# Re-timed group-wise transposes, support products and row normalisation in the first layer's streaming loop, with an extra ordering wait in the last layer's combine

A Trainium2 kernel in raw Bass, reviewed for correctness before it was run.

## The reference

~~~python
import numpy as np
import jax
import jax.numpy as jnp
def _softmax(x, axis=-1):
    return jax.nn.softmax(x, axis=axis)
def _gelu(x):
    return jax.nn.gelu(x, approximate=True)
def _silu(x):
    return jax.nn.silu(x)
def _sigmoid(x):
    return jax.nn.sigmoid(x)
def _layernorm(x, axis=-1, eps=1e-05):
    m = jnp.mean(x, axis=axis, keepdims=True)
    v = jnp.var(x, axis=axis, keepdims=True)
    return (x - m) / jnp.sqrt(v + eps)
def _scatter_add(tgt, idx, src, axis=0):
    return tgt.at[idx].add(src)
def _segment_sum(src, seg, n):
    return jax.ops.segment_sum(src, seg, n)
kernel_name = 'mk_adj_resnorm_d4_adj_r2_82d9f9'
def setup_inputs(seed: int=0):
    np.random.seed(seed)
    _w = jnp.asarray
    def _rec_inputs():
        import jax
        import jax.numpy as jnp
        _gk = jax.random.key(seed)
        x = -9.806e-05 + 1 * jax.random.normal(jax.random.fold_in(_gk, 1), (4096, 64), jnp.float32)
        _w = (1.0 + jnp.arange(4096, dtype=jnp.float32)) ** (-0.5)
        _w = _w / _w.mean()
        _pij = jnp.clip(0.000488281 * _w[:, None] * _w[None, :], 0.0, 1.0)
        _a = jax.random.uniform(jax.random.fold_in(_gk, 2), (4096, 4096)) < _pij
        _af = _a.astype(jnp.float32)
        adj = _af
        return (x, adj)
    x, adj = _rec_inputs()
    def _L0_gnn_setup():
        import jax, jax.numpy as jnp
        import numpy as np
        N, D_IN, D_OUT = (4096, 64, 64)
        MAX_NEIGH = 100
        DECAY = 0.5
        key = jax.random.key(seed)
        k1, k2, k3, k4 = jax.random.split(key, 4)
        stdv = 1.0 / np.sqrt(D_OUT)
        inputs = {'input': jax.random.normal(k1, (N, D_IN), dtype=jnp.float32), 'adj': jax.random.randint(k2, (N, N), 0, 2).astype(jnp.float32), 'weight': jax.random.uniform(k3, (D_IN, D_OUT), minval=-stdv, maxval=stdv, dtype=jnp.float32), 'bias': jax.random.uniform(k4, (D_OUT,), minval=-stdv, maxval=stdv, dtype=jnp.float32)}
        return inputs
    _L0_gnn_all = _L0_gnn_setup()
    _L0_gnn_in = {k: v for k, v in _L0_gnn_all.items() if k in ('weight', 'bias')}
    del _L0_gnn_all
    def _L1_gnn_setup():
        import jax, jax.numpy as jnp
        import numpy as np
        N, D = (6144, 64)
        def _ggc(x, adj, W, wih, whh, bih, bhh):
            m = adj @ (x @ W)
            gi = m @ wih.T + bih
            gh = x @ whh.T + bhh
            i_r, i_z, i_n = jnp.split(gi, 3, axis=-1)
            h_r, h_z, h_n = jnp.split(gh, 3, axis=-1)
            r = jax.nn.sigmoid(i_r + h_r)
            z = jax.nn.sigmoid(i_z + h_z)
            n = jnp.tanh(i_n + r * h_n)
            return (1.0 - z) * n + z * x
        key = jax.random.key(seed)
        ks = jax.random.split(key, 8)
        s = 1.0 / np.sqrt(D)
        return {'x': jax.random.normal(ks[0], (N, D), jnp.float32), 'adj': jax.random.uniform(ks[1], (N, N), jnp.float32), 'W1': jax.random.normal(ks[2], (D, D), jnp.float32) * s, 'wih1': jax.random.normal(ks[3], (3 * D, D), jnp.float32) * s, 'whh1': jax.random.normal(ks[4], (3 * D, D), jnp.float32) * s, 'bih1': jnp.zeros((3 * D,), jnp.float32), 'bhh1': jnp.zeros((3 * D,), jnp.float32), 'W2': jax.random.normal(ks[5], (D, D), jnp.float32) * s, 'wih2': jax.random.normal(ks[6], (3 * D, D), jnp.float32) * s, 'whh2': jax.random.normal(ks[7], (3 * D, D), jnp.float32) * s, 'bih2': jnp.zeros((3 * D,), jnp.float32), 'bhh2': jnp.zeros((3 * D,), jnp.float32)}
    _L1_gnn_all = _L1_gnn_setup()
    _L1_gnn_in = {k: v for k, v in _L1_gnn_all.items() if k in ('W1', 'wih1', 'whh1', 'bih1', 'bhh1', 'W2', 'wih2', 'whh2', 'bih2', 'bhh2')}
    del _L1_gnn_all
    def _L2_gnn_setup():
        import jax, jax.numpy as jnp
        import numpy as np
        N = 8192
        IN_C = 64
        OUT_C = 64
        key = jax.random.key(seed)
        k1, k2, k3 = jax.random.split(key, 3)
        g_data = jax.random.normal(k1, (N, IN_C), dtype=jnp.float32)
        g_adj = jax.random.uniform(k2, (N, N), dtype=jnp.float32)
        bound = 1.44 * np.sqrt(6.0 / (IN_C + OUT_C))
        W = jax.random.uniform(k3, (IN_C, OUT_C), dtype=jnp.float32, minval=-bound, maxval=bound)
        return {'g_data': g_data, 'g_adj': g_adj, 'W': W}
    _L2_gnn_all = _L2_gnn_setup()
    _L2_gnn_in = {k: v for k, v in _L2_gnn_all.items() if k in ('W',)}
    del _L2_gnn_all
    def _L3_gnn_setup():
        import jax, jax.numpy as jnp
        import numpy as np
        N = 8192
        F_IN = 64
        F_OUT = 64
        key = jax.random.key(seed)
        k1, k2, k3 = jax.random.split(key, 3)
        features = jax.random.normal(k1, (N, F_IN), dtype=jnp.float32)
        adj = jax.random.uniform(k2, (N, N), dtype=jnp.float32)
        W = jax.random.normal(k3, (F_OUT, 2 * F_IN), dtype=jnp.float32)
        return {'features': features, 'adj': adj, 'W': W}
    _L3_gnn_all = _L3_gnn_setup()
    _L3_gnn_in = {k: v for k, v in _L3_gnn_all.items() if k in ('W',)}
    del _L3_gnn_all
    return {'x': x, 'adj': adj, 'L0_gnn_weight': _L0_gnn_in['weight'], 'L0_gnn_bias': _L0_gnn_in['bias'], 'L1_gnn_W1': _L1_gnn_in['W1'], 'L1_gnn_wih1': _L1_gnn_in['wih1'], 'L1_gnn_whh1': _L1_gnn_in['whh1'], 'L1_gnn_bih1': _L1_gnn_in['bih1'], 'L1_gnn_bhh1': _L1_gnn_in['bhh1'], 'L1_gnn_W2': _L1_gnn_in['W2'], 'L1_gnn_wih2': _L1_gnn_in['wih2'], 'L1_gnn_whh2': _L1_gnn_in['whh2'], 'L1_gnn_bih2': _L1_gnn_in['bih2'], 'L1_gnn_bhh2': _L1_gnn_in['bhh2'], 'L2_gnn_W': _L2_gnn_in['W'], 'L3_gnn_W': _L3_gnn_in['W']}
def reference(x, adj, L0_gnn_weight, L0_gnn_bias, L1_gnn_W1, L1_gnn_wih1, L1_gnn_whh1, L1_gnn_bih1, L1_gnn_bhh1, L1_gnn_W2, L1_gnn_wih2, L1_gnn_whh2, L1_gnn_bih2, L1_gnn_bhh2, L2_gnn_W, L3_gnn_W):
    import jax
    import jax.numpy as jnp
    def _L0_gnn_ref(input, adj, weight, bias):
        import jax, jax.numpy as jnp
        import numpy as np
        N, D_IN, D_OUT = (4096, 64, 64)
        MAX_NEIGH = 100
        DECAY = 0.5
        support = input @ weight
        mask = (adj != 0).astype(support.dtype)
        rank = jnp.cumsum(mask, axis=1)
        deg = rank[:, -1:]
        k = jnp.minimum(deg, float(MAX_NEIGH))
        pos = rank - (deg - k)
        w = mask * jnp.where(pos > 0, DECAY ** (k - pos), 0.0)
        out = w @ support + bias
        return out
    def _L1_gnn_ref(x, adj, W1, wih1, whh1, bih1, bhh1, W2, wih2, whh2, bih2, bhh2):
        import jax, jax.numpy as jnp
        import numpy as np
        N, D = (6144, 64)
        def _ggc(x, adj, W, wih, whh, bih, bhh):
            m = adj @ (x @ W)
            gi = m @ wih.T + bih
            gh = x @ whh.T + bhh
            i_r, i_z, i_n = jnp.split(gi, 3, axis=-1)
            h_r, h_z, h_n = jnp.split(gh, 3, axis=-1)
            r = jax.nn.sigmoid(i_r + h_r)
            z = jax.nn.sigmoid(i_z + h_z)
            n = jnp.tanh(i_n + r * h_n)
            return (1.0 - z) * n + z * x
        h = jax.nn.relu(_ggc(x, adj, W1, wih1, whh1, bih1, bhh1))
        return jax.nn.relu(_ggc(h, adj, W2, wih2, whh2, bih2, bhh2))
    def _L2_gnn_ref(g_data, g_adj, W):
        import jax, jax.numpy as jnp
        import numpy as np
        N = 8192
        IN_C = 64
        OUT_C = 64
        n = g_adj.shape[0]
        a = g_adj + jnp.eye(n, dtype=g_adj.dtype)
        deg = a.sum(axis=1)
        dinv = jnp.where(deg > 0, deg ** (-0.5), 0.0)
        a_norm = dinv[:, None] * a * dinv[None, :]
        out = a_norm @ g_data
        out = out @ W
        return out
    def _L3_gnn_ref(features, adj, W):
        import jax, jax.numpy as jnp
        import numpy as np
        N = 8192
        F_IN = 64
        F_OUT = 64
        neigh = jnp.matmul(adj, features)
        deg = jnp.sum(adj, axis=1, keepdims=True) + 1.0
        neigh = neigh / deg
        data = jnp.concatenate([features, neigh], axis=-1)
        return jnp.matmul(data, W.T)
    x = _layernorm(x + _L0_gnn_ref(x, adj, L0_gnn_weight, L0_gnn_bias), axis=-1)
    x = _layernorm(x + _L1_gnn_ref(x, adj, L1_gnn_W1, L1_gnn_wih1, L1_gnn_whh1, L1_gnn_bih1, L1_gnn_bhh1, L1_gnn_W2, L1_gnn_wih2, L1_gnn_whh2, L1_gnn_bih2, L1_gnn_bhh2), axis=-1)
    x = _layernorm(x + _L2_gnn_ref(x, adj, L2_gnn_W), axis=-1)
    x = _layernorm(x + _L3_gnn_ref(x, adj, L3_gnn_W), axis=-1)
    return x
_drawn_inputs = setup_inputs
def setup_inputs(seed=0):
    import zlib
    import numpy as np
    out = dict(_drawn_inputs(seed))
    spreads = {'L1_gnn_bih1': (0.0, 0.445),
     'L1_gnn_bhh1': (0.0, 0.8),
     'L1_gnn_bih2': (0.0, 0.1),
     'L1_gnn_bhh2': (0.0, 0.468)}
    factors = {}
    for name, (base, spread) in spreads.items():
        noise = np.random.default_rng([zlib.crc32(name.encode()), seed]).standard_normal(out[name].shape)
        drawn = base * np.exp(spread * noise) if base else spread * noise
        out[name] = jnp.asarray(drawn.astype(out[name].dtype))
    for name, factor in factors.items():
        out[name] = (out[name] * factor).astype(out[name].dtype)
    return out
~~~

## The kernel before

This version deadlocked:

~~~text
DeadlockException: Deadlock detected!
simulate(): machine quiescent with 25 timeline(s) still parked — deadlock:
  core 0 I-1001: parked on DeviceAcquire { device: Engine { engine: DVE, component: WAIT_STAGE }, role: OTHER, parts: DeviceParts { mask: 65535, mode: 0 } }
  core 0 I-1003: parked on DeviceAcquire { device: Engine { engine: DVE, component: WAIT_STAGE }, role: OTHER, parts: DeviceParts { mask: 65535, mode: 0 } }
  core 0 I-1005: parked on DeviceAcquire { device: Engine { engine: DVE, component: WAIT_STAGE }, role: OTHER, parts: DeviceParts { mask: 65535, mode: 0 } }
  core 0 I-1007: parked on DeviceAcquire { device: Engine { engine: DVE, component: WAIT_STAGE }, role: OTHER, parts: DeviceParts { mask: 65535, mode: 0 } }
  core 0 I-1009: parked on DeviceAcquire { device: Engine { engine: DVE, component: WAIT_STAGE }, role: OTHER, parts: DeviceParts { mask: 65535, mode: 0 } }
  core 0 I-1011: parked on DeviceAcquire { device: Engine { engine: DVE, component: WAIT_STAGE }, role: OTHER, parts: DeviceParts { mask: 65535, mode: 0 } }
  core 0 I-164: parked on SemWait { wait: SyncWait { sync_type: semaphore, id: 142, ant_name: Some("var_ready"), wait_mode: sem_ge_imm, wait_value: Some(2), wait_reg: None }, receive_overhead_ns: 35 }
  core 0 I-166: parked on DeviceAcquire { device: Engine { engine: Pool, component: WAIT_STAGE }, role: OTHER, parts: DeviceParts { mask: 65535, mode: 0 } }
[cut]
~~~

~~~python
from contextlib import ExitStack
import concourse.bass as bass
from concourse import mybir
N, D = 4096, 64
P = 128
JB = N // P
GC = 512
G = N // GC
B = GC // P
Q = G // 2
JP = JB // 2
NLOAD = 16
MAX_NEIGH = 100
STEP = 128
KEEP = 127 * STEP
CUT = KEEP - MAX_NEIGH * STEP
SCALE = 256.0
EPS = 1e-5
LAYERS = 5
COMBINE_AT, TURN_AT = 6, 28
ALU = mybir.AluOpType
ACT = mybir.ActivationFunctionType
AX = mybir.AxisListType.X
F32, F16, BF16 = mybir.dt.float32, mybir.dt.float16, mybir.dt.bfloat16
FP8, I16 = mybir.dt.float8e4, mybir.dt.int16
LN_OPS = 8
def build(nc, a):
    with ExitStack() as ctx:
        def sb(name, shape, dt=F32):
            return ctx.enter_context(nc.sbuf_tensor(name, shape, dt))
        def ps(name, shape):
            return ctx.enter_context(nc.psum_tensor(name, shape, F32))
        def sem(name):
            return ctx.enter_context(nc.semaphore(name))
        adjT = sb("adjT", [P, Q, JB, 2 * GC], FP8)
        xT = sb("xT", [D + 2, N])
        xrow = sb("xrow", [P, JB, D])
        hrow = sb("hrow", [P, JB, D])
        S = [sb(f"S{i}", [P, JB, 2 * D], F16) for i in range(2)]
        wgt = sb("wgt", [P, 2, 2, GC], I16)
        yT = sb("yT", [P, 2, GC])
        rz = sb("rz", [P, B, 2 * D])
        nn = sb("nn", [P, B, D])
        t1 = sb("t1", [P, B, D])
        t2 = sb("t2", [P, B, D])
        z = sb("z", [P, B, D])
        zc = sb("zc", [P, B, D])
        sq = sb("sq", [P, B, D])
        stat = sb("stat", [P, 4, B])
        rstd = sb("rstd", [P, B])
        mhalf = sb("mhalf", [P, JB])
        degrow = sb("degrow", [1, 2, GC])
        deg1 = sb("deg1", [P, JB])
        rdeg = sb("rdeg", [P, JB])
        dinv = sb("dinv", [P, JB])
        dinvS = sb("dinvS", [P, JB])
        consts = sb("consts", [P, 3 * P + D])
        tri = sb("tri", [P, P], BF16)
        fix = sb("fix", [P, P], BF16)
        eye8 = sb("eye8", [P, P], FP8)
        w_y = sb("w_y", [P, 2 * 3 * D + 2 * D])
        w_s = sb("w_s", [D, 3 * D])
        w_h = sb("w_h", [D + 2, 2, 4 * D])
        w_a = sb("w_a", [D, D])
        bias0 = sb("bias0", [P, D])
        one = sb("one", [1, 1])
        cutb = sb("cutb", [P, 1])
        identity = consts[:, 2 * P:3 * P]
        merge0 = consts[:, 3 * P:3 * P + D]
        V = [ps(f"V{c}", [P, GC]) for c in range(2)]
        Y = [ps(f"Y{c}", [P, GC]) for c in range(2)]
        gates = ps("gates", [P, B, 4 * D])
        turn = ps("turn", [P, GC])
        sup = ps("sup", [P, B, 2 * D])
        degcol = sup[:, :, D:D + G]
        rowsum = [gates[:, 2 * c, :].rearrange("p (b d) -> p b d", d=D) for c in range(2)]
        load = [sem(f"load{i}") for i in range(NLOAD)]
        small_in = sem("small_in")
        wh_zero = sem("wh_zero")
        wh_in = sem("wh_in")
        xT_in = sem("xT_in")
        const_ready = sem("const_ready")
        bias_added = sem("bias_added")
        v_done = [sem(f"v_done{c}") for c in range(2)]
        w_ready = [sem(f"w_ready{c}") for c in range(2)]
        v_total = [sem(f"v_total{c}") for c in range(2)]
        deg_ready = [sem(f"deg_ready{c}") for c in range(2)]
        degcol_done = sem("degcol_done")
        deg_step = sem("deg_step")
        dinv_pow = sem("dinv_pow")
        dinv_ready = sem("dinv_ready")
        y_done = sem("y_done")
        y_out = sem("y_out")
        combined = sem("combined")
        comb_read = sem("comb_read")
        rz_ready = sem("rz_ready")
        n_in = sem("n_in")
        n_ready = sem("n_ready")
        chain = sem("chain")
        var_ready = sem("var_ready")
        rstd_ready = sem("rstd_ready")
        rows_ready = sem("rows_ready")
        turned = sem("turned")
        xT_ready = sem("xT_ready")
        sup_done = sem("sup_done")
        hi_ready = sem("hi_ready")
        t_ready = sem("t_ready")
        s_ready = sem("s_ready")
        stored = sem("stored")
        def adj_tile(q, jb, c):
            return adjT[:, q, jb, c * GC:(c + 1) * GC]
        TURNS = {0: 0, 1: G, 3: 2 * G}
        SUPS = {-1: 0, 0: G, 1: 2 * G}
        SPLITS = {-1: 0, 0: G, 1: 2 * G, 2: 3 * G, 3: 4 * G}
        NSMALL = 11
        block = ctx.enter_context(nc.Block())
        @block.sync
        def _(sp):
            sp.dma_start(xT[0:D, :], a["xT"]).then_inc(xT_in, 16)
            sp.dma_start(consts[:, :], a["consts"]).then_inc(small_in, 16)
            for i, name in enumerate(("w0", "W1", "W2")):
                sp.dma_start(w_s[:, i * D:(i + 1) * D], a[name]).then_inc(small_in, 16)
            sp.dma_start(xrow[:, :, :], a["xrow"]).then_inc(small_in, 16)
            sp.dma_start(bias0[:, :], a["bias"].to_broadcast([P, D])).then_inc(small_in, 16)
            for half in range(2):
                rows = slice(half * D, (half + 1) * D)
                sp.dma_start(w_y[rows, 0:3 * D], a["wih1T"]).then_inc(small_in, 16)
                sp.dma_start(w_y[rows, 3 * D:6 * D], a["wih2T"]).then_inc(small_in, 16)
                sp.dma_start(w_y[rows, 6 * D:7 * D], a["L2W"]).then_inc(small_in, 16)
                sp.dma_start(w_y[rows, 7 * D:8 * D], a["L3WT"][D:2 * D, :]).then_inc(small_in, 16)
            sp.dma_start(w_a[:, :], a["L3WT"][0:D, :]).then_inc(small_in, 16)
            sp.wait_ge(wh_zero, 2)
            for l in range(2):
                sp.dma_start(w_h[0:D, l, 0:2 * D], a[f"whh{l + 1}T"][:, 0:2 * D]).then_inc(wh_in, 16)
                sp.dma_start(w_h[0:D, l, 3 * D:4 * D], a[f"whh{l + 1}T"][:, 2 * D:3 * D]).then_inc(wh_in, 16)
                sp.dma_start(w_h[D:D + 1, l, 0:3 * D], a[f"bih{l + 1}"]).then_inc(wh_in, 16)
                sp.dma_start(w_h[D + 1:D + 2, l, 0:2 * D], a[f"bhh{l + 1}"][:, 0:2 * D]).then_inc(wh_in, 16)
                sp.dma_start(w_h[D + 1:D + 2, l, 3 * D:4 * D], a[f"bhh{l + 1}"][:, 2 * D:3 * D]).then_inc(wh_in, 16)
            for g in range(G):
                sp.wait_ge(rows_ready, 4 * G + g + 1)
                sp.dma_start(a["out"][g], xrow[:, g * B:(g + 1) * B, :]).then_inc(stored, 16)
            sp.wait_ge(stored, 16 * G)
        @block.gpsimd
        def _(pool):
            def rsqrt_rows(e):
                pool.wait_ge(var_ready, e + 1)
                nc.gpsimd.tensor_tensor(rstd[:, :], stat[:, 3, :], mhalf[:, 0:B], ALU.pow).then_inc(rstd_ready, 1)
            for q in range(Q):
                for n in range(JP):
                    i = q * JP + n
                    if i >= NLOAD:
                        pool.wait_ge(load[i % NLOAD], 16 * (i // NLOAD))
                    jp = JP - 1 - n
                    pool.dma_start(adjT[:, q, 2 * jp:2 * jp + 2, :], a["adjT"][q, jp]).then_inc(load[i % NLOAD], 16)
                    if i == 1:
                        pool.wait_ge(small_in, 16 * (6 + 9))
                        nc.gpsimd.tensor_tensor(xrow[:, :, :], xrow[:, :, :],
                                                bias0[:, None, :].to_broadcast([P, JB, D]), ALU.add).then_inc(bias_added, 1)
                    if i == 2:
                        pool.wait_ge(const_ready, 5)
                    if q >= 1 and n == 13:
                        rsqrt_rows(2 * q - 2)
                    if q >= 2 and n == 5:
                        rsqrt_rows(2 * q - 3)
            rsqrt_rows(2 * Q - 3)
            rsqrt_rows(2 * Q - 2)
            rsqrt_rows(2 * Q - 1)
            pool.wait_ge(deg_step, 1)
            nc.gpsimd.tensor_tensor(dinv[:, :], deg1[:, :], mhalf[:, :], ALU.pow).then_inc(dinv_pow, 1)
            for e in range(G, 4 * G):
                rsqrt_rows(e)
        @block.scalar
        def _(act):
            def take_y(e):
                act.wait_ge(y_done, e + 1)
                if not isinstance(e, int) or e >= 2:
                    act.wait_ge(combined, e - 1)
                nc.scalar.activation(yT[:, e % 2, :], Y[e % 2][:, :], ACT.Copy).then_inc(y_out, 1)
            def take_xT(layer, g):
                act.wait_ge(turned, TURNS[layer] + g + 1)
                nc.scalar.activation(xT[0:D, g * GC:(g + 1) * GC], turn[0:D, :], ACT.Copy).then_inc(xT_ready, 1)
            def hi_of_support(layer, g):
                act.wait_ge(sup_done, SUPS[layer] + (G - g if layer < 0 else g + 1))
                nc.scalar.activation(S[(layer + 1) % 2][:, g * B:(g + 1) * B, 0:D], sup[:, :, 0:D], ACT.Copy)\
                    .then_inc(hi_ready, 1)
            def hi_of_rows(layer, g):
                act.wait_ge(t_ready, (layer - 2) * G + g + 1)
                nc.scalar.activation(S[(layer + 1) % 2][:, g * B:(g + 1) * B, 0:D], t1[:, :, :], ACT.Copy)\
                    .then_inc(hi_ready, 1)
            for g in range(G - 1, -1, -1):
                hi_of_support(-1, g)
            for q in range(Q):
                for t in range(JB):
                    act.wait_ge(v_done[0], q * JB + t + 1)
                    nc.scalar.activation(wgt[:, 0, t % 2, :], V[0][:, :], ACT.Relu, bias=cutb[:, 0:1])\
                        .then_inc(w_ready[0], 1)
                    if q >= 1:
                        if t == 0:
                            take_y(2 * q - 2)
                            take_y(2 * q - 1)
                        if t == 12:
                            take_xT(0, 2 * q - 2)
                        if t == 14:
                            hi_of_support(0, 2 * q - 2)
                        if t == 26:
                            take_xT(0, 2 * q - 1)
                        if t == 28:
                            hi_of_support(0, 2 * q - 1)
                act.wait_ge(v_total[0], q + 1)
                if q >= 1:
                    act.wait_ge(degcol_done, q)
                nc.scalar.activation(degrow[:, 0, :], V[0][0:1, :], ACT.Copy).then_inc(deg_ready[0], 1)
            for e in (G - 2, G - 1):
                take_y(e)
            for e in (G - 2, G - 1):
                take_xT(0, e)
                hi_of_support(0, e)
            for layer in range(1, LAYERS):
                for g in range(G):
                    e = layer * G + g
                    take_y(e)
                    if layer in (1, 2):
                        act.wait_ge(combined, e + 1)
                        nc.scalar.activation(rz[:, :, :], gates[:, :, 0:2 * D], ACT.Sigmoid).then_inc(rz_ready, 1)
                        act.wait_ge(n_in, e - G + 1)
                        nc.scalar.activation(nn[:, :, :], t2[:, :, :], ACT.Tanh).then_inc(n_ready, 1)
                    if layer == 1:
                        take_xT(1, g)
                        hi_of_support(1, g)
                    if layer == 2:
                        hi_of_rows(2, g)
                    if layer == 3:
                        hi_of_rows(3, g)
                        take_xT(3, g)
        @block.vector
        def _(dve):
            steps = [0]
            def did(ins):
                steps[0] += 1
                ins.then_inc(chain, 1)
            def after():
                dve.wait_ge(chain, steps[0])
            def norm_step(k, e, dst):
                if k < 7:
                    after()
                if k == 0:
                    did(nc.vector.tensor_reduce(stat[:, 0, :], z[:, :, :], AX, ALU.add))
                if k == 1:
                    did(nc.vector.tensor_scalar(stat[:, 1, :], stat[:, 0, :], -1.0 / D, None, ALU.mult))
                if k == 2:
                    did(nc.vector.tensor_tensor(zc[:, :, :], z[:, :, :],
                                                stat[:, 1, :, None].to_broadcast([P, B, D]), ALU.add))
                if k == 3:
                    did(nc.vector.tensor_tensor(sq[:, :, :], zc[:, :, :], zc[:, :, :], ALU.mult))
                if k == 4:
                    did(nc.vector.tensor_reduce(stat[:, 2, :], sq[:, :, :], AX, ALU.add))
                if k == 5:
                    nc.vector.tensor_scalar(stat[:, 3, :], stat[:, 2, :], 1.0 / D, EPS, ALU.mult, ALU.add)\
                        .then_inc(var_ready, 1)
                if k == 6:
                    pass
                if k == 7:
                    dve.wait_ge(rstd_ready, e + 1)
                    nc.vector.tensor_tensor(dst, zc[:, :, :], rstd[:, :, None].to_broadcast([P, B, D]), ALU.mult)\
                        .then_inc(rows_ready, 1)
            def rows0(e, k):
                grp = xrow[:, e * B:(e + 1) * B, :]
                if k == 0:
                    if e == 0:
                        dve.wait_ge(bias_added, 1)
                    dve.wait_ge(combined, e + 1)
                    did(nc.vector.tensor_tensor(z[:, :, :], rowsum[e % 2], grp, ALU.add))
                    after()
                elif k <= LN_OPS:
                    norm_step(k - 1, e, grp)
            def lo_of_support(layer, g):
                n = SPLITS[layer] + (G - g if layer < 0 else g + 1)
                dve.wait_ge(hi_ready, n)
                s = S[(layer + 1) % 2][:, g * B:(g + 1) * B, :]
                nc.vector.tensor_tensor(s[:, :, D:2 * D], sup[:, :, 0:D], s[:, :, 0:D], ALU.subtract)\
                    .then_inc(s_ready, 1)
            def split_rows(layer, g):
                dve.wait_ge(hi_ready, SPLITS[layer] + g + 1)
                s = S[(layer + 1) % 2][:, g * B:(g + 1) * B, :]
                nc.vector.tensor_tensor(s[:, :, D:2 * D], t1[:, :, :], s[:, :, 0:D], ALU.subtract)\
                    .then_inc(s_ready, 1)
            nc.vector.memset(w_h[:, :, :], 0.0).then_inc(wh_zero, 1)
            nc.vector.memset(xT[D:D + 2, :], 1.0).then_inc(wh_zero, 1)
            nc.vector.memset(mhalf[:, :], -0.5).then_inc(const_ready, 1)
            nc.vector.memset(one[:, :], 1.0).then_inc(const_ready, 1)
            nc.vector.memset(cutb[:, :], -float(CUT)).then_inc(const_ready, 1)
            dve.wait_ge(small_in, 16 * (6 + 9))
            nc.vector.tensor_scalar(w_s[:, :], w_s[:, :], SCALE, None, ALU.mult).then_inc(const_ready, 1)
            nc.vector.tensor_copy(tri[:, :], consts[:, 0:P]).then_inc(const_ready, 1)
            nc.vector.tensor_copy(fix[:, :], consts[:, P:2 * P]).then_inc(const_ready, 1)
            nc.vector.tensor_copy(eye8[:, :], consts[:, 2 * P:3 * P], saturate=False).then_inc(const_ready, 1)
            nc.vector.tensor_scalar(w_y[:, :], w_y[:, :], 1.0 / SCALE, None, ALU.mult).then_inc(const_ready, 1)
            for g in range(G - 1, -1, -1):
                lo_of_support(-1, g)
            for q in range(Q):
                for t in range(JB):
                    dve.wait_ge(v_done[1], q * JB + t + 1)
                    nc.vector.tensor_scalar(wgt[:, 1, t % 2, :], V[1][:, :], -float(CUT), 0.0, ALU.add, ALU.max)\
                        .then_inc(w_ready[1], 1)
                    if q >= 1:
                        if 2 <= t < 11:
                            rows0(2 * q - 2, t - 2)
                        if t == 14:
                            lo_of_support(0, 2 * q - 2)
                        if 16 <= t < 25:
                            rows0(2 * q - 1, t - 16)
                        if t == 28:
                            lo_of_support(0, 2 * q - 1)
                dve.wait_ge(v_total[1], q + 1)
                if q >= 1:
                    dve.wait_ge(degcol_done, q)
                nc.vector.tensor_copy(degrow[:, 1, :], V[1][0:1, :]).then_inc(deg_ready[1], 1)
            for e in (G - 2, G - 1):
                for k in range(LN_OPS + 1):
                    rows0(e, k)
                lo_of_support(0, e)
            dve.wait_ge(degcol_done, Q)
            nc.vector.tensor_scalar(deg1[:, :].rearrange("p (g b) -> p b g", b=B), degcol, -1.0 / STEP, 1.0, ALU.mult, ALU.add).then_inc(deg_step, 1)
            dve.wait_ge(deg_step, 1)
            nc.vector.reciprocal(rdeg[:, :], deg1[:, :]).then_inc(dinv_ready, 1)
            dve.wait_ge(dinv_pow, 1)
            nc.vector.tensor_scalar(dinvS[:, :], dinv[:, :], SCALE, None, ALU.mult).then_inc(dinv_ready, 1)
            dve.wait_ge(dinv_ready, 2)
            def gated(layer, g, old):
                e = layer * G + g
                dve.wait_ge(rz_ready, e - G + 1)
                did(nc.vector.tensor_tensor(t1[:, :, :], rz[:, :, 0:D], gates[:, :, 3 * D:4 * D], ALU.mult))
                after()
                nc.vector.tensor_tensor(t2[:, :, :], t1[:, :, :], gates[:, :, 2 * D:3 * D], ALU.add).then_inc(n_in, 1)
                dve.wait_ge(n_ready, e - G + 1)
                did(nc.vector.tensor_tensor(t1[:, :, :], old, nn[:, :, :], ALU.subtract))
                after()
                did(nc.vector.tensor_tensor(t2[:, :, :], t1[:, :, :], rz[:, :, D:2 * D], ALU.mult))
                after()
                did(nc.vector.tensor_tensor(z[:, :, :], t2[:, :, :], nn[:, :, :], ALU.add))
                after()
            for layer in range(1, LAYERS):
                for g in range(G):
                    e = layer * G + g
                    blk = slice(g * B, (g + 1) * B)
                    if layer == 1:
                        gated(1, g, xrow[:, blk, :])
                        nc.vector.tensor_scalar(hrow[:, blk, :], z[:, :, :], 0.0, None, ALU.max).then_inc(rows_ready, 1)
                        lo_of_support(1, g)
                        continue
                    if layer == 2:
                        gated(2, g, hrow[:, blk, :])
                        did(nc.vector.scalar_tensor_tensor(out=z[:, :, :], in0=z[:, :, :], scalar=0.0,
                                                           in1=xrow[:, blk, :], op0=ALU.max, op1=ALU.add))
                    if layer == 3:
                        dve.wait_ge(combined, e + 1)
                        did(nc.vector.tensor_tensor(t2[:, :, :], rowsum[0],
                                                    dinv[:, blk, None].to_broadcast([P, B, D]), ALU.mult))
                        after()
                        did(nc.vector.tensor_tensor(z[:, :, :], t2[:, :, :], xrow[:, blk, :], ALU.add))
                    if layer == 4:
                        dve.wait_ge(combined, e + 1)
                        did(nc.vector.tensor_tensor(t2[:, :, :], rowsum[0],
                                                    rdeg[:, blk, None].to_broadcast([P, B, D]), ALU.mult))
                        after()
                        did(nc.vector.tensor_tensor(t1[:, :, :], t2[:, :, :], rowsum[1], ALU.add))
                        after()
                        did(nc.vector.tensor_tensor(z[:, :, :], t1[:, :, :], xrow[:, blk, :], ALU.add))
                    for k in range(LN_OPS):
                        norm_step(k, e - G, xrow[:, blk, :])
                    if layer < 4:
                        dve.wait_ge(rows_ready, e + 1)
                        if layer == 2:
                            nc.vector.tensor_tensor(t1[:, :, :], xrow[:, blk, :],
                                                    dinvS[:, blk, None].to_broadcast([P, B, D]), ALU.mult)\
                                .then_inc(t_ready, 1)
                        else:
                            nc.vector.tensor_scalar(t1[:, :, :], xrow[:, blk, :], SCALE, None, ALU.mult)\
                                .then_inc(t_ready, 1)
                        split_rows(layer, g)
        @block.tensor
        def _(pe):
            def support(layer, g):
                if layer < 0:
                    if g < G - 1:
                        pe.wait_ge(s_ready, G - 1 - g)
                else:
                    pe.wait_ge(xT_ready, TURNS[layer] + g + 1)
                    pe.wait_ge(s_ready, SPLITS[layer] + g)
                for b in range(B):
                    c0 = g * GC + b * P
                    mm = nc.tensor.matmul(sup[:, b, 0:D], xT[0:D, c0:c0 + P],
                                          w_s[:, (layer + 1) * D:(layer + 2) * D], start=True, stop=True)
                mm.then_inc(sup_done, 1)
            def transpose_rows(layer, g):
                rows = hrow if layer == 1 else xrow
                pe.wait_ge(rows_ready, layer * G + g + 1)
                n = TURNS[layer] + g
                if not isinstance(n, int) or n > 0:
                    pe.wait_ge(xT_ready, n)
                for b in range(B):
                    mm = nc.tensor.transpose(turn[0:D, b * P:(b + 1) * P], rows[:, g * B + b, :], identity)
                mm.then_inc(turned, 1)
            def combine(layer, g):
                e = layer * G + g
                pe.wait_ge(y_out, e + 1)
                if layer == 0:
                    if not isinstance(e, int) or e >= 1:
                        pe.wait_ge(rows_ready, e)
                else:
                    pe.wait_ge(rows_ready, e)
                for b in range(B):
                    c0 = g * GC + b * P
                    y = yT[:, g % 2, b * P:(b + 1) * P]
                    if layer == 0:
                        mm = nc.tensor.matmul(rowsum[g % 2][:, b, :], y, merge0, start=True, stop=True)
                    if layer in (1, 2):
                        l = layer - 1
                        nc.tensor.matmul(gates[:, b, :], xT[:, c0:c0 + P], w_h[:, l, :], start=True, stop=False)
                        mm = nc.tensor.matmul(gates[:, b, 0:3 * D], y, w_y[:, l * 3 * D:(l + 1) * 3 * D],
                                              start=False, stop=True, skip_group_check=True)
                    if layer == 3:
                        mm = nc.tensor.matmul(rowsum[0][:, b, :], y, w_y[:, 6 * D:7 * D], start=True, stop=True)
                    if layer == 4:
                        nc.tensor.matmul(rowsum[0][:, b, :], y, w_y[:, 7 * D:8 * D], start=True, stop=True)
                        mm = nc.tensor.matmul(rowsum[1][:, b, :], xT[0:D, c0:c0 + P], w_a[:, :], start=True, stop=True)
                mm.then_inc(combined, 1)
            def finish(layer, g):
                if layer in (0, 1, 3):
                    transpose_rows(layer, g)
                if layer in (0, 1):
                    support(layer, g)
            def weigh(q, t, c):
                if t == 0 and q >= 1:
                    pe.wait_ge(y_out, 2 * (q - 1) + c + 1)
                jb = JB - 1 - t
                if q == 0 and t % B == 0:
                    pe.wait_ge(s_ready, t // B + 1)
                mm = nc.tensor.matmul(Y[c][:, :], S[0][:, jb, :], wgt[:, c, t % 2, :].bitcast(BF16),
                                      start=(t == 0), stop=(t == JB - 1), skip_group_check=True)
                if t == JB - 1:
                    mm.then_inc(y_done, 1)
            def degrees(q):
                for c in range(2):
                    pe.wait_ge(deg_ready[c], q + 1)
                    for b in range(B):
                        mm = nc.tensor.matmul(degcol[:, b, 2 * q + c:2 * q + c + 1],
                                              degrow[:, c, b * P:(b + 1) * P], one[:, :], start=True, stop=True)
                mm.then_inc(degcol_done, 1)
            pe.wait_ge(xT_in, 16)
            pe.wait_ge(const_ready, 8)
            for g in range(G - 1, -1, -1):
                support(-1, g)
            for q in range(Q):
                for t in range(JB):
                    jb = JB - 1 - t
                    if t % 2 == 0:
                        i = q * JP + t // 2
                        pe.wait_ge(load[i % NLOAD], 16 * (i // NLOAD + 1))
                    for c in range(2):
                        if t == 0:
                            if q >= 1:
                                pe.wait_ge(deg_ready[c], q)
                        else:
                            pe.wait_ge(w_ready[c], q * JB + t)
                            nc.tensor.matmul(V[c][:, :], fix[:, :], adj_tile(q, jb + 1, c), start=False, stop=False,
                                             skip_group_check=True)
                        nc.tensor.matmul(V[c][:, :], tri[:, :], adj_tile(q, jb, c), start=(t == 0), stop=False,
                                         skip_group_check=True).then_inc(v_done[c], 1)
                        if t >= 1:
                            weigh(q, t - 1, c)
                    if q >= 1:
                        if t == 3:
                            degrees(q - 1)
                        if t == 1:
                            combine(0, 2 * q - 2)
                        if t == 11:
                            finish(0, 2 * q - 2)
                        if t == 13:
                            combine(0, 2 * q - 1)
                        if t == 25:
                            finish(0, 2 * q - 1)
                for c in range(2):
                    pe.wait_ge(w_ready[c], (q + 1) * JB)
                    nc.tensor.matmul(V[c][:, :], fix[:, :], adj_tile(q, 0, c), start=False, stop=True,
                                     skip_group_check=True).then_inc(v_total[c], 1)
                    weigh(q, JB - 1, c)
            for c in range(2):
                combine(0, G - 2 + c)
                finish(0, G - 2 + c)
            degrees(Q - 1)
            pe.wait_ge(wh_in, 16 * 10)
            for layer in range(1, LAYERS):
                for g in range(G):
                    e = layer * G + g
                    pe.wait_ge(y_out, e - 1)
                    for jb in range(JB):
                        if g == 0 and jb % B == 0:
                            pe.wait_ge(s_ready, SPLITS[layer - 1] + jb // B + 1)
                        if jb == COMBINE_AT and e > G:
                            combine((e - 1) // G, (e - 1) % G)
                        if jb == TURN_AT - B and e > G and g == 0 or jb == TURN_AT and g > 0:
                            finish((e - 1) // G, (e - 1) % G)
                        last = jb == JB - 1
                        mm = nc.tensor.matmul(Y[g % 2][:, :], S[layer % 2][:, jb, :], adj_tile(g // 2, jb, g % 2),
                                              start=(jb == 0), stop=last and layer != 3, skip_group_check=True)
                    if layer == 3:
                        for b in range(B):
                            mm = nc.tensor.matmul(Y[g % 2][:, b * P:(b + 1) * P], S[1][:, g * B + b, :], eye8[:, :],
                                                  start=False, stop=(b == B - 1), skip_group_check=True)
                    mm.then_inc(y_done, 1)
            combine(LAYERS - 1, G - 1)
def kernel(x, adj, L0_gnn_weight, L0_gnn_bias, L1_gnn_W1, L1_gnn_wih1, L1_gnn_whh1, L1_gnn_bih1, L1_gnn_bhh1,
           L1_gnn_W2, L1_gnn_wih2, L1_gnn_whh2, L1_gnn_bih2, L1_gnn_bhh2, L2_gnn_W, L3_gnn_W):
    import numpy as np
    import concourse.bacc as bacc
    from concourse.bass_utils import run_bass_kernel_spmd
    def flat(v):
        return np.ascontiguousarray(v)
    x, adj = np.asarray(x), np.asarray(adj)
    behind = np.tril(np.ones((P, P), np.float32), -1)
    eye = np.eye(P, dtype=np.float32)
    tri = KEEP * eye - STEP * behind
    merge0 = np.concatenate([eye[0:D, 0:D]] * 2) * np.float32(2.0 ** (127 - MAX_NEIGH) / SCALE)
    arrays = {
        "adjT": flat(adj.reshape(Q, 2 * GC, JP, 2, P).transpose(0, 2, 4, 3, 1)).reshape(Q, JP, P, 4 * GC),
        "xT": flat(x.T),
        "xrow": flat(x.reshape(JB, P, D).transpose(1, 0, 2)),
        "consts": flat(np.concatenate([tri, -STEP - tri, eye, merge0], axis=1)),
        "w0": flat(L0_gnn_weight), "bias": flat(np.asarray(L0_gnn_bias).reshape(1, D)),
        "W1": flat(L1_gnn_W1), "W2": flat(L1_gnn_W2),
        "wih1T": flat(np.asarray(L1_gnn_wih1).T), "wih2T": flat(np.asarray(L1_gnn_wih2).T),
        "whh1T": flat(np.asarray(L1_gnn_whh1).T), "whh2T": flat(np.asarray(L1_gnn_whh2).T),
        "bih1": flat(np.asarray(L1_gnn_bih1).reshape(1, 3 * D)), "bhh1": flat(np.asarray(L1_gnn_bhh1).reshape(1, 3 * D)),
        "bih2": flat(np.asarray(L1_gnn_bih2).reshape(1, 3 * D)), "bhh2": flat(np.asarray(L1_gnn_bhh2).reshape(1, 3 * D)),
        "L2W": flat(L2_gnn_W), "L3WT": flat(np.asarray(L3_gnn_W).T),
    }
    nc = bacc.Bacc("TRN2", target_bir_lowering=False, num_devices=1)
    aps = {n: nc.dram_tensor(f"in_{n}", v.shape, mybir.dt.from_np(v.dtype), kind="ExternalInput").ap()
           for n, v in arrays.items()}
    aps["out"] = nc.dram_tensor("out_rows", (G, P, B * D), F32, kind="ExternalOutput").ap()
    build(nc, aps)
    r = run_bass_kernel_spmd(nc, [{f"in_{n}": v for n, v in arrays.items()}], core_ids=[0])
    rows = r.results[0]["out_rows"]
    return flat(rows.reshape(G, P, B, D).transpose(0, 2, 1, 3)).reshape(N, D)
~~~

## The change

The first layer streams adjacency blocks through PE, ScalarE and VectorE, and hides the previous pass's normalise, transpose and next-support work in fixed slots of that loop. The change splits the transpose from the support product on PE and moves the matching ScalarE and VectorE slots, so that each consumer's slot follows its producer's. The last layer's combine now also waits explicitly for the transposed rows it multiplies. The aim is a schedule in which no engine waits for work that another issues only later.

~~~diff
--- before.py
+++ after.py
@@ -197,15 +197,15 @@
                     if q >= 1:
                         if t == 0:
                             take_y(2 * q - 2)
                             take_y(2 * q - 1)
-                        if t == 12:
+                        if t == 13:
                             take_xT(0, 2 * q - 2)
-                        if t == 14:
+                        if t == 15:
                             hi_of_support(0, 2 * q - 2)
-                        if t == 26:
+                        if t == 28:
                             take_xT(0, 2 * q - 1)
-                        if t == 28:
+                        if t == 30:
                             hi_of_support(0, 2 * q - 1)
                 act.wait_ge(v_total[0], q + 1)
                 if q >= 1:
                     act.wait_ge(degcol_done, q)
@@ -304,13 +304,13 @@
                         .then_inc(w_ready[1], 1)
                     if q >= 1:
                         if 2 <= t < 11:
                             rows0(2 * q - 2, t - 2)
-                        if t == 14:
+                        if t == 16:
                             lo_of_support(0, 2 * q - 2)
-                        if 16 <= t < 25:
-                            rows0(2 * q - 1, t - 16)
-                        if t == 28:
+                        if 17 <= t < 26:
+                            rows0(2 * q - 1, t - 17)
+                        if t == 31:
                             lo_of_support(0, 2 * q - 1)
                 dve.wait_ge(v_total[1], q + 1)
                 if q >= 1:
                     dve.wait_ge(degcol_done, q)
@@ -408,8 +408,10 @@
                     if not isinstance(e, int) or e >= 1:
                         pe.wait_ge(rows_ready, e)
                 else:
                     pe.wait_ge(rows_ready, e)
+                if layer == 4:
+                    pe.wait_ge(xT_ready, TURNS[3] + g + 1)
                 for b in range(B):
                     c0 = g * GC + b * P
                     y = yT[:, g % 2, b * P:(b + 1) * P]
                     if layer == 0:
@@ -473,14 +475,18 @@
                         if t == 3:
                             degrees(q - 1)
                         if t == 1:
                             combine(0, 2 * q - 2)
-                        if t == 11:
-                            finish(0, 2 * q - 2)
+                        if t == 12:
+                            transpose_rows(0, 2 * q - 2)
+                        if t == 14:
+                            support(0, 2 * q - 2)
                         if t == 13:
                             combine(0, 2 * q - 1)
-                        if t == 25:
-                            finish(0, 2 * q - 1)
+                        if t == 27:
+                            transpose_rows(0, 2 * q - 1)
+                        if t == 29:
+                            support(0, 2 * q - 1)
                 for c in range(2):
                     pe.wait_ge(w_ready[c], (q + 1) * JB)
                     nc.tensor.matmul(V[c][:, :], fix[:, :], adj_tile(q, 0, c), start=False, stop=True,
                                      skip_group_check=True).then_inc(v_total[c], 1)
~~~

## The check

The check is the build for the chip, then a run in the instruction-level simulator with its race detector on. The run must end, and the outputs must be finite and agree with the reference within bounds. The ways it can end:

A. it passes
B. a data race: two accesses to the same memory (SBUF, PSUM or DRAM) that nothing orders, a PSUM bank conflict among them
C. a semaphore race: a wait that different increments can meet, or an increment or clear that is not ordered with a wait and can change what the wait sees
D. deadlock or hang: instructions wait on each other for ever, whether the build finds the cycle, the simulator stops, or the run times out
E. NaN or inf turns up in an output or on the way
F. wrong values: finite, but they differ from the reference by more than the check allows
G. a read of memory that was never written or still holds another tile's data, or an access out of bounds
H. the build refuses the kernel: no space, an operand or instruction that the hardware rules do not allow, or a check of the builder such as low-precision accumulation
I. the chip stops the program with an error

## The review, before the run

**The old cycle.** PE at t=11 ran `finish`, whose `support` waited on `xT_ready`. ScalarE produced that only at t=12, behind `v_done[0]` of t=12, which PE had not issued.

**New slots, passes q=1..3.** PE's main work at t needs ScalarE's and VectorE's main work at t-1. An extra at t may therefore wait on another engine's extra at an earlier slot.
- First group: rows finish on VectorE t=10, transpose PE 12, `take_xT` ScalarE 13, support PE 14, hi ScalarE 15, lo VectorE 16.
- Second group: combine PE 13, `rows0` VectorE 17..25 (nine steps, k=0..8), transpose PE 27, `take_xT` 28, support 29, hi 30, lo 31.

Every wait points backwards, so the loop has no cycle.

**Pool.** `rsqrt_rows` runs e=0 at q=1 n=13, then 1, 2, 3, 4, then 5, 6, 7 after the loop. e=1 sits at q=2 n=5, behind loads that need no compute because adjT is fully resident. VectorE's wait at q=1 t=25 is met.

**Counts.**
- `small_in` gets 15 increments of 16 and `wh_in` gets 10.
- `xT_ready` reaches 8, 16 and 24, which matches `TURNS`.
- `hi_ready` and `s_ready` reach 40, which matches `SPLITS`.
- The new wait `TURNS[3] + g + 1` is 17..24, and all 24 increments come before `take_y(32)` on ScalarE, so it cannot block.

**Layers 1–4.**
- `Y` and `yT` reuse is ordered by `y_out >= e-1` and `combined >= e-1`.
- `gates` is ordered by `rows_ready >= e`.
- `S[0]` and `S[1]` alternate behind finished layers.
- ScalarE's read of `t1` is protected by `hi_ready`, and `rz`/`nn` by the combine and `n_in` chains.

**Numerics.** `tri + fix` is -128 everywhere. The int16 result, 128*(100 - later), read as bf16, is a power of two, and 2^27/256 in `merge0` restores the scale. KEEP and -16384 are exact in bf16. The hi/lo fp16 supports at scale 256 stay in range. Layout, degree and GRU column order agree with the reference.

**PSUM banks.** V, Y, `gates`, `turn` and `sup` fill all eight. `rowsum[0]` and `rowsum[1]` lie in different `gates` banks. `turn` is guarded by `xT_ready`.

`sup` is one 2 KiB bank, and `degcol = sup[:, :, D:D + G]` shares it with the support columns.
- Inside the loop, `degrees(q - 1)` at t=3 comes after `w_ready[1] >= q*JB+3`. That follows VectorE's lo read of the previous pass, so it is ordered.
- Each `support` waits on `s_ready` for the preceding lo, so it is ordered too.

The tail is different. After the loop PE runs `combine(0, G - 2 + c)` and `finish(0, G - 2 + c)`, then `degrees(Q - 1)`. `finish(0, 7)` ends with `support(0, 7)`, which increments `sup_done`. That releases ScalarE's `hi_of_support(0, 7)`, which reads `sup[:, :, 0:D]` on all 128 partitions. VectorE's lo reads the same columns next.

PE's next instructions are the eight `degrees` matmuls into columns D+6 and D+7 of the four blocks of that bank. Their only wait is `deg_ready[c] >= 4`, met long before. Nothing waits on `hi_ready` or `s_ready` = 16.

The columns differ, so bytes do not overlap and values would survive an address-only view. The bank and all four quadrants are the same. The PSUM page of the Trainium skill says a TensorE write against a ScalarE or VectorE access in one bank and quadrant collides even at disjoint columns. Eight fp32 matmuls issued straight after the support product should overlap a 256-element ScalarE read.

The earlier version stopped in pass 1, so its run says nothing about this tail. The place that deserves the least trust is `degrees(Q - 1)` directly after `finish(0, G - 1)`. A wait on `s_ready >= 2 * G` there, or running `degrees` before the last support, would order it.

A pass remains possible if the detector compares bytes only.

Chances: A 0.21, B 0.67, C 0.02, D 0.04, E 0.01, F 0.03, G 0.01, H 0.005, I 0.005.

Forecast: B

## The result

The version failed with a data race.

~~~text
PsumBankConflict: PSUM bank conflict (core 0): Activation READ(sup) and the earlier PE WRITE(sup) both use PSUM bank 7, partitions 0-31, and nothing orders them: the earlier instruction is PE instruction #928 and engine Activation is only synchronized with PE instructions through #920. Two engines may not access one 2048-byte PSUM bank within the same 32-partition quadrant at the same time, reads included and whether or not their bytes overlap (here partitions 0-127 on PE and 0-127 on Activation): the bank is one single-ported RAM per partition and the hardware does not arbitrate. On trn2 the NEFF runs to completion and NRT reports TRAINIUM_NC_ERROR_TYPE_PSUM_COLLISION (NRT_EXEC_COMPLETED_WITH_ERR, code 1004), a colliding read can return corrupted data and a colliding Activation or DVE write is mostly dropped; measured for every pairing of a PE write, an Activation read or write and a DVE read or write in one block, clean across quadrants and across banks. Order the two with a semaphore wait, or put them on different banks. (neuron-cc's scheduler fences such pairs, in a pass concourse does not run; Tile serializes the accesses to each PSUM bank.)
Prior Instruction I-3374 :  PE Matmult out=[dt.float32@sup_set+455:[[512, 128], [1, 1]]] in=[dt.float32@one_set:[[1, 1], [1, 1]], dt.float32@degrow_set+896:[[1024, 1], [1, 128]]] start_tensor_calc=True stop_tensor_calc=True tile_size=(32, 128) tile_position=(0, 0)  update:S[degcol_done]++1
Current Instruction I-617 : ACT Activation wait:S[sup_done]>=16 out=[dt.float16@S1_set+3584:[[4096, 128], [128, 4], [1, 64]]] in=[dt.float32@sup_set:[[512, 128], [128, 4], [1, 64]], 0, 1, 0] func=ActivationFunctionType.Copy  update:S[hi_ready]++1
~~~

## The repair

A later version passed the same check. Against the failing version:

~~~diff
--- before.py
+++ after.py
@@ -43,6 +43,7 @@
         nn = sb("nn", [P, B, D])
         t1 = sb("t1", [P, B, D])
         t2 = sb("t2", [P, B, D])
+        ts = sb("ts", [P, B, D])
         z = sb("z", [P, B, D])
         zc = sb("zc", [P, B, D])
         sq = sb("sq", [P, B, D])
@@ -163,10 +164,10 @@
                     if q >= 2 and n == 5:
                         rsqrt_rows(2 * q - 3)
             rsqrt_rows(2 * Q - 3)
+            pool.wait_ge(deg_step, 1)
+            nc.gpsimd.tensor_tensor(dinv[:, :], deg1[:, :], mhalf[:, :], ALU.pow).then_inc(dinv_pow, 1)
             rsqrt_rows(2 * Q - 2)
             rsqrt_rows(2 * Q - 1)
-            pool.wait_ge(deg_step, 1)
-            nc.gpsimd.tensor_tensor(dinv[:, :], deg1[:, :], mhalf[:, :], ALU.pow).then_inc(dinv_pow, 1)
             for e in range(G, 4 * G):
                 rsqrt_rows(e)
         @block.scalar
@@ -185,7 +186,7 @@
                     .then_inc(hi_ready, 1)
             def hi_of_rows(layer, g):
                 act.wait_ge(t_ready, (layer - 2) * G + g + 1)
-                nc.scalar.activation(S[(layer + 1) % 2][:, g * B:(g + 1) * B, 0:D], t1[:, :, :], ACT.Copy)\
+                nc.scalar.activation(S[(layer + 1) % 2][:, g * B:(g + 1) * B, 0:D], ts[:, :, :], ACT.Copy)\
                     .then_inc(hi_ready, 1)
             for g in range(G - 1, -1, -1):
                 hi_of_support(-1, g)
@@ -282,7 +283,7 @@
             def split_rows(layer, g):
                 dve.wait_ge(hi_ready, SPLITS[layer] + g + 1)
                 s = S[(layer + 1) % 2][:, g * B:(g + 1) * B, :]
-                nc.vector.tensor_tensor(s[:, :, D:2 * D], t1[:, :, :], s[:, :, 0:D], ALU.subtract)\
+                nc.vector.tensor_tensor(s[:, :, D:2 * D], ts[:, :, :], s[:, :, 0:D], ALU.subtract)\
                     .then_inc(s_ready, 1)
             nc.vector.memset(w_h[:, :, :], 0.0).then_inc(wh_zero, 1)
             nc.vector.memset(xT[D:D + 2, :], 1.0).then_inc(wh_zero, 1)
@@ -315,16 +316,16 @@
                 if q >= 1:
                     dve.wait_ge(degcol_done, q)
                 nc.vector.tensor_copy(degrow[:, 1, :], V[1][0:1, :]).then_inc(deg_ready[1], 1)
-            for e in (G - 2, G - 1):
-                for k in range(LN_OPS + 1):
-                    rows0(e, k)
-                lo_of_support(0, e)
             dve.wait_ge(degcol_done, Q)
             nc.vector.tensor_scalar(deg1[:, :].rearrange("p (g b) -> p b g", b=B), degcol, -1.0 / STEP, 1.0, ALU.mult, ALU.add).then_inc(deg_step, 1)
             dve.wait_ge(deg_step, 1)
             nc.vector.reciprocal(rdeg[:, :], deg1[:, :]).then_inc(dinv_ready, 1)
             dve.wait_ge(dinv_pow, 1)
             nc.vector.tensor_scalar(dinvS[:, :], dinv[:, :], SCALE, None, ALU.mult).then_inc(dinv_ready, 1)
+            for e in (G - 2, G - 1):
+                for k in range(LN_OPS + 1):
+                    rows0(e, k)
+                lo_of_support(0, e)
             dve.wait_ge(dinv_ready, 2)
             def gated(layer, g, old):
                 e = layer * G + g
@@ -371,11 +372,11 @@
                     if layer < 4:
                         dve.wait_ge(rows_ready, e + 1)
                         if layer == 2:
-                            nc.vector.tensor_tensor(t1[:, :, :], xrow[:, blk, :],
+                            nc.vector.tensor_tensor(ts[:, :, :], xrow[:, blk, :],
                                                     dinvS[:, blk, None].to_broadcast([P, B, D]), ALU.mult)\
                                 .then_inc(t_ready, 1)
                         else:
-                            nc.vector.tensor_scalar(t1[:, :, :], xrow[:, blk, :], SCALE, None, ALU.mult)\
+                            nc.vector.tensor_scalar(ts[:, :, :], xrow[:, blk, :], SCALE, None, ALU.mult)\
                                 .then_inc(t_ready, 1)
                         split_rows(layer, g)
         @block.tensor
@@ -418,7 +419,8 @@
                         mm = nc.tensor.matmul(rowsum[g % 2][:, b, :], y, merge0, start=True, stop=True)
                     if layer in (1, 2):
                         l = layer - 1
-                        nc.tensor.matmul(gates[:, b, :], xT[:, c0:c0 + P], w_h[:, l, :], start=True, stop=False)
+                        nc.tensor.matmul(gates[:, b, :], xT[:, c0:c0 + P], w_h[:, l, :], start=True, stop=True,
+                                         skip_group_check=True)
                         mm = nc.tensor.matmul(gates[:, b, 0:3 * D], y, w_y[:, l * 3 * D:(l + 1) * 3 * D],
                                               start=False, stop=True, skip_group_check=True)
                     if layer == 3:
@@ -443,6 +445,7 @@
                 if t == JB - 1:
                     mm.then_inc(y_done, 1)
             def degrees(q):
+                pe.wait_ge(s_ready, G + 2 * q)
                 for c in range(2):
                     pe.wait_ge(deg_ready[c], q + 1)
                     for b in range(B):
@@ -491,10 +494,13 @@
                     nc.tensor.matmul(V[c][:, :], fix[:, :], adj_tile(q, 0, c), start=False, stop=True,
                                      skip_group_check=True).then_inc(v_total[c], 1)
                     weigh(q, JB - 1, c)
-            for c in range(2):
-                combine(0, G - 2 + c)
-                finish(0, G - 2 + c)
             degrees(Q - 1)
+            combine(0, G - 2)
+            transpose_rows(0, G - 2)
+            pe.wait_ge(deg_step, 1)
+            support(0, G - 2)
+            combine(0, G - 1)
+            finish(0, G - 1)
             pe.wait_ge(wh_in, 16 * 10)
             for layer in range(1, LAYERS):
                 for g in range(G):
~~~

## Which parts matter

Each of these was run through the same check:

- only the part of the repair at lines 46 to 46 (from `z = sb("z", [P, B, D])`) of the failing version: failed with a data race, as before
- only the part of the repair at lines 446 to 498 (from `for c in range(2):`) of the failing version: deadlocked ("DeadlockException: Deadlock detected! / simulate(): machine quiescent with 22 timeline(s) still parked — deadlock: /   core 0 I-1294: parked on SemWait { wait: SyncWait { sync_type: semaphore, id: 148, ant_name: Some("hi_ready"), wait_mode: sem_ge_imm, wait_value: Some(15), wait_reg: None }, receive_overhead_ns: 7 }")
- the repair without its part at lines 166 to 188 (from `rsqrt_rows(2 * Q - 2)`) of the failing version: deadlocked ("DeadlockException: Deadlock detected! / simulate(): machine quiescent with 23 timeline(s) still parked — deadlock: /   core 0 I-1280: parked on SemWait { wait: SyncWait { sync_type: semaphore, id: 132, ant_name: Some("dinv_pow"), wait_mode: sem_ge_imm, wait_value: Some(1), wait_reg: None }, receive_overhead_ns: 7 }")
- the repair without its part at lines 285 to 321 (from `nc.vector.tensor_tensor(s[:, :, D:2 * D], t1[:, :, :], s[:, :, 0:D], A`) of the failing version: deadlocked ("DeadlockException: Deadlock detected! / simulate(): machine quiescent with 24 timeline(s) still parked — deadlock: /   core 0 I-1292: parked on SemWait { wait: SyncWait { sync_type: semaphore, id: 143, ant_name: Some("rstd_ready"), wait_mode: sem_ge_imm, wait_value: Some(7), wait_reg: None }, receive_overhead_ns: 7 }")
- the repair without its part at lines 328 to 374 (from `dve.wait_ge(dinv_ready, 2)`) of the failing version: deadlocked ("DeadlockException: Deadlock detected! / simulate(): machine quiescent with 33 timeline(s) still parked — deadlock: /   core 0 I-1283: parked on SemWait { wait: SyncWait { sync_type: semaphore, id: 138, ant_name: Some("rz_ready"), wait_mode: sem_ge_imm, wait_value: Some(1), wait_reg: None }, receive_overhead_ns: 7 }")
- the repair without its part at lines 446 to 498 (from `for c in range(2):`) of the failing version: deadlocked ("DeadlockException: Deadlock detected! / simulate(): machine quiescent with 25 timeline(s) still parked — deadlock: /   core 0 I-1276: parked on SemWait { wait: SyncWait { sync_type: semaphore, id: 130, ant_name: Some("degcol_done"), wait_mode: sem_ge_imm, wait_value: Some(4), wait_reg: None }, receive_overhead_ns: 7 }")

## Why

**The fault.** `sup` is one PSUM bank with two uses. Columns 0:D of each block hold support products, and `degcol = sup[:, :, D:D + G]` holds the degree columns. After the streaming loop PE runs `combine(0, G - 2 + c)` and `finish(0, G - 2 + c)` for both groups, then `degrees(Q - 1)`. Nothing between the last support product and the degree matmuls waits for the readers of `sup`. This tail is the same in the version before, whose run deadlocked inside the streaming loop; with that deadlock gone, the run reaches it.

**The message, decoded.** The PE write is at `sup_set+455` = 3·128 + 64 + 7. That is block b=3, column D+7, so q=3, c=1: the last matmul of `degrees(3)`, which also carries `degcol_done`. The Activation waits for `sup_done` >= 16 and writes at `S1_set+3584` = 28·128, so g=7: `hi_of_support(0, 7)`.

The wait covers PE only through #920, the matmul that carries the sixteenth `sup_done`. The eight degree matmuls are #921 to #928. Their own waits, `pe.wait_ge(deg_ready[c], q + 1)`, concern `degrow` and were met by the end of pass 3. The bytes are disjoint, but the bank and quadrants are the same. VectorE's `lo_of_support(0, 7)` is equally unordered against these matmuls.

**What removes it.** By reading, two lines of the PE part, which were not run on their own: `degrees(Q - 1)` moves ahead of the tail's combines and supports, and `degrees` gains `pe.wait_ge(s_ready, G + 2 * q)`. For q=3 that is 14, so the lo read of group 5 is finished. Without it the c=0 matmuls could meet that read, because VectorE's last `w_ready[1]` of the pass comes before its t=31 lo. In later supports, `sup_done` follows the degree matmuls in PE order. This is a real ordering, not a silenced check.

**What hangs together.** `pe.wait_ge(deg_step, 1)` orders VectorE's `degcol` read before `support(0, 6)` writes the bank. It forces VectorE to do its `deg_step` earlier, and VectorE's wait for `dinv_pow`, moved along with it, forces Pool's `pow` earlier; the part runs show how the pieces hang together:
- PE part alone: VectorE sits at `hi_ready` >= 15 in `lo_of_support(0, G - 2)`, and its `deg_step` comes later in its code. PE waits for `deg_step` before the support that would lead to that `hi_ready`.
- Without the Pool part: VectorE waits for `dinv_pow` ahead of `rows0(6)`. Pool still has `rsqrt_rows(6)`, which needs `rows0(6)`, ahead of the `pow`.
- Without the part that removes VectorE's old loop: VectorE waits for `rstd_ready` >= 7 ahead of `deg_step`. Pool waits for `deg_step` ahead of `rsqrt_rows(6)`.
- Without the PE part: VectorE waits for `degcol_done` >= 4 ahead of `rows0(6)`. PE's `degrees(3)` comes after `finish(0, 6)`, which needs those rows.
- Without the lines at 328 to 374 the tail's `rows0` and `lo_of_support` calls are missing altogether, so that deadlock says little.

**Apart from this race.** The buffer `ts` touches no PSUM; adding its allocation alone left the race. The changed `stop` flags on `gates` do not touch `sup`. Neither the switch from `t1` to `ts` nor the flags were run separately, so whether a later fault needed them is open.

**A smaller repair, not run:** `pe.wait_ge(s_ready, 2 * G)` before the failing version's last `degrees(Q - 1)`. VectorE reaches its sixteenth `s_ready` without needing anything from `degrees(3)`, so it adds no cycle. It would remove this pair; whether everything after it passes is not shown.

## On a chip

Yes, if the two accesses overlap in time: the PSUM page of the Trainium skill reports such a PE write and ScalarE read in one bank and quadrant, disjoint columns included, as raising PSUM_COLLISION with status 1004 and mostly corrupting the read. The code issues the degree matmuls directly behind the product that releases the reader, so overlap is likely, but no chip run of this kernel is shown.

## The review in hindsight

The review was right, and named the exact pair. The deciding step was to follow the bank rather than the columns past the end of the loop: "PE's next instructions are the eight `degrees` matmuls into columns D+6 and D+7 of the four blocks of that bank. Their only wait is `deg_ready[c] >= 4`, met long before." It had already separated the in-loop calls, which later `w_ready[1]` values order, from the tail call, which nothing orders.

One remedy was loose: "running `degrees` before the last support, would order it". That depends on the spot. Placed between `combine(0, 7)` and `finish(0, 7)`, the matmuls would have behind them only `rows_ready` >= 7, earlier waits and their own `deg_ready` waits, and could meet the reads of group 6's support. After `transpose_rows(0, 7)`, which needs `rows_ready` >= 8, they would follow that lo read. The repair that passed moves `degrees` earlier and adds an `s_ready` wait. The review's other remedy, a wait on `s_ready >= 2 * G`, needs no such care; it was not run.

## What to carry to other kernels

When two uses share a PSUM bank, order every access of one against every access of the other by a different engine, by bank and quadrant, since disjoint columns do not separate two engines. Check the drain after a loop on its own: a wait of the next trip may order the accesses inside the loop and be absent at the end. Before moving a producer earlier on one engine or adding a wait there, walk the program order of each engine in its chain, because taking only some pieces of the repair here turned the race into a deadlock.
